# A change to a kernel

A Trainium2 kernel in raw Bass. Each change is traced through the code before it is run; then its result is given, and at the end why.

## The inputs

From the reference program:

~~~python
kernel_name = 'mk_seq_preln_d1_jaxref_r8_30298d'
_drawn_inputs = setup_inputs
def setup_inputs(seed: int=0):
    np.random.seed(seed)
    _w = jnp.asarray
    def _L0_attn_setup():
        import jax, jax.numpy as jnp
        import numpy as np
        D_MODEL = 128
        N_HEADS = 16
        D_HEAD = D_MODEL // N_HEADS
        B, L = (2, 256)
        key = jax.random.key(seed)
        ks = jax.random.split(key, 9)
        s = 1.0 / np.sqrt(D_MODEL)
        inp = {'x': jax.random.normal(ks[0], (B, L, D_MODEL), dtype=jnp.float32)}
        for i, name in enumerate(['wq', 'wk', 'wv', 'wo']):
            inp[name + '_w'] = jax.random.normal(ks[1 + 2 * i], (D_MODEL, D_MODEL), dtype=jnp.float32) * s
            inp[name + '_b'] = jax.random.normal(ks[2 + 2 * i], (D_MODEL,), dtype=jnp.float32) * 0.01
        return inp
    _L0_attn_in = _L0_attn_setup()
    def _L0_ffn_setup():
        import jax, jax.numpy as jnp
        import numpy as np
        NUM_EXPERTS = 8
        TOP_K = 2
        key = jax.random.key(seed)
        ks = jax.random.split(key, 6)
        B, S, D, H, E = (4, 128, 128, 256, NUM_EXPERTS)
        x = jax.random.normal(ks[0], (B, S, D), dtype=jnp.float32)
        Wg = jax.random.normal(ks[1], (D, E), dtype=jnp.float32) * 0.02
        W1 = jax.random.normal(ks[2], (E, D, H), dtype=jnp.float32) * 0.02
        b1 = jax.random.normal(ks[3], (E, H), dtype=jnp.float32) * 0.02
        W2 = jax.random.normal(ks[4], (E, H, D), dtype=jnp.float32) * 0.02
        b2 = jax.random.normal(ks[5], (E, D), dtype=jnp.float32) * 0.02
        return {'x': x, 'Wg': Wg, 'W1': W1, 'b1': b1, 'W2': W2, 'b2': b2}
    _L0_ffn_in = _L0_ffn_setup()
    _d = {'L0_attn_x': _L0_attn_in['x'], 'L0_attn_wq_w': _L0_attn_in['wq_w'], 'L0_attn_wq_b': _L0_attn_in['wq_b'], 'L0_attn_wk_w': _L0_attn_in['wk_w'], 'L0_attn_wk_b': _L0_attn_in['wk_b'], 'L0_attn_wv_w': _L0_attn_in['wv_w'], 'L0_attn_wv_b': _L0_attn_in['wv_b'], 'L0_attn_wo_w': _L0_attn_in['wo_w'], 'L0_attn_wo_b': _L0_attn_in['wo_b'], 'L0_ffn_Wg': _L0_ffn_in['Wg'], 'L0_ffn_W1': _L0_ffn_in['W1'], 'L0_ffn_b1': _L0_ffn_in['b1'], 'L0_ffn_W2': _L0_ffn_in['W2'], 'L0_ffn_b2': _L0_ffn_in['b2']}
    _x0 = _d['L0_attn_x']
    _d['L0_attn_x'] = jax.random.normal(jax.random.fold_in(jax.random.key(seed), 1), (8, 512, 128), dtype=_x0.dtype)
    del _x0
    return _d
def setup_inputs(seed=0):
    import zlib
    import numpy as np
    out = dict(_drawn_inputs(seed))
    spreads = {}
    factors = {'L0_attn_wq_b': 5.877,
     'L0_attn_wk_b': 8.0,
     'L0_attn_wv_b': 8.0,
     'L0_attn_wo_b': 200.0,
     'L0_ffn_Wg': 21.42,
     'L0_ffn_W1': 24.238,
     'L0_ffn_b1': 178.831,
     'L0_ffn_W2': 8.0,
     'L0_ffn_b2': 200.0}
    for name, (base, spread) in spreads.items():
        noise = np.random.default_rng([zlib.crc32(name.encode()), seed]).standard_normal(out[name].shape)
        drawn = base * np.exp(spread * noise) if base else spread * noise
        out[name] = jnp.asarray(drawn.astype(out[name].dtype))
    for name, factor in factors.items():
        out[name] = (out[name] * factor).astype(out[name].dtype)
    return out
~~~

## The kernel

This version passes the check below. Parts that the changes do not touch are left out, as marked.

~~~python
from contextlib import ExitStack
import concourse.bass as bass
from concourse import mybir
ALU = mybir.AluOpType
ACT = mybir.ActivationFunctionType
AX_X = mybir.AxisListType.X
F32 = mybir.dt.float32
BF16 = mybir.dt.bfloat16
I32 = mybir.dt.int32
U32 = mybir.dt.uint32
P = 128
HEADS = 16
DH = P // HEADS
EPS = 1e-5
def wait(eng, sem, value, most=None):
    if isinstance(value, int):
        value = value if most is None else min(value, most)
        if value <= 0:
            return
    eng.wait_ge(sem, value)
def tile_slots(stages, n_tiles):
    lags = [lag for lag, _ in stages]
    for s in range(min(lags), n_tiles + max(lags)):
        for lag, stage in stages:
            if 0 <= s - lag < n_tiles:
                stage(s - lag)
def preln_linear_attention_moe(nc, x, w_qkv, b_qkv, w_o, b_o, w_gate, w1, b1, w2, b2, out):
    B, L, D = x.shape
    E, _, H = w1.shape
    T = L // P
    N = B * T
    TOKENS = N * P
    HC = H // P
    OUTER = D * DH
    K = 2
    ROW = D + 2
    REGION = TOKENS + P
    PAD_BLOCK = E * REGION
    NOWHERE = K * TOKENS
    G = 16
    W = 4
    READ = 6
    STATE_AFTER = 7
    BLOCKS = (K * TOKENS + E * (P - 1)) // P
    RING = 4
    OUTER_RING = 4
    QKV_RING = 3 * T
    AHEAD = [range(0, T), range(T, 2 * T), range(2 * T, N)]
    assert D == P and T == 4 and H == HC * P
    with ExitStack() as ctx:
        def sb(name, shape, dt=F32):
            return ctx.enter_context(nc.sbuf_tensor(name, shape, dt))
        def sem(name):
            return ctx.enter_context(nc.semaphore(name))
        dispatched = nc.dram_tensor("dispatched", [PAD_BLOCK + P, ROW], F32, kind="Internal").ap()
        returned = nc.dram_tensor("returned", [K * TOKENS, D], F32, kind="Internal").ap()
        ident = sb("ident", [P, P])
        causal = sb("causal", [P, P])
        earlier = sb("earlier", [P, P], BF16)
        ones = sb("ones", [P, P], BF16)
        headmask = sb("headmask", [P, P])
        expert_no = sb("expert_no", [P, E])
        region_of = sb("region_of", [1, E])
        region_h = sb("region_h", [P, E], BF16)
        block_no = sb("block_no", [1, BLOCKS])
        block_row = sb("block_row", [1, BLOCKS])
        padding = sb("padding", [P, ROW])
# ... lines 68 to 77 left out
        w2_sb = sb("w2_sb", [P, HC, E * D])
        b2_bc = sb("b2_bc", [P, E * D])
        x_sb = sb("x_sb", [P, N * D])
# ... lines 81 to 87 left out
        back = sb("back", [P, N * K * D])
# ... lines 89 to 92 left out
        outer = sb("outer", [P, OUTER_RING, OUTER])
        state = sb("state", [P, T, D])
        prod = sb("prod", [P, 2, OUTER])
# ... lines 96 to 101 left out
        rows = sb("rows", [P, N, K, ROW])
# ... lines 103 to 111 left out
        picked = sb("picked", [P, B + 1, T + 1, E], BF16)
        place_of = sb("place_of", [P, T, K, E])
        slot = sb("slot", [P, N * K], I32)
        cnt_i = sb("cnt_i", [1, E], I32)
        end_row = sb("end_row", [1, E], I32)
        n_blocks = sb("n_blocks", [1, E])
        one_row = sb("one_row", [1, E])
        end_block = sb("end_block", [1, E])
        jump = sb("jump", [1, E])
        past = sb("past", [1, BLOCKS, E])
        skipped = sb("skipped", [1, BLOCKS, E])
        row_f = sb("row_f", [1, BLOCKS])
        expert_f = sb("expert_f", [1, BLOCKS])
        row_at = sb("row_at", [1, BLOCKS], I32)
        w1_at = sb("w1_at", [1, BLOCKS], I32)
        b1_at = sb("b1_at", [1, BLOCKS], I32)
        w2_at = sb("w2_at", [1, BLOCKS], I32)
        xt = sb("xt", [P, G, ROW])
        xT = sb("xT", [P, W, P])
        w1_of = sb("w1_of", [P, W, H])
        hT = sb("hT", [P, W, HC, P])
        yb = sb("yb", [P, 2, D])
        y_sb = sb("y_sb", [P, G, D])
        ps = ctx.enter_context(nc.psum_tensor("ps", [P, 8, 512], F32))
# ... lines 136 to 146 left out
        ps_cnt = ps[0:1, 7, P + T * E:P + T * E + E]
        ps_x = [ps[:, u, 0:P] for u in range(2)]
        ps_h = [ps[:, 2 + u, 0:H] for u in range(2)]
        ps_y = [ps[:, 4 + u, 0:D] for u in range(2)]
        passed, fills, ident_done, masks_done, ids_done, consts = (
            sem("passed"), sem("fills"), sem("ident_done"), sem("masks_done"), sem("ids_done"), sem("consts"))
        x_in = [sem(f"x_in{b}") for b in range(B)]
        w_qkv_in, w_o_in, w_g_in, w_ffn = sem("w_qkv_in"), sem("w_o_in"), sem("w_g_in"), sem("w_ffn")
# ... lines 155 to 159 left out
        outer_pool, outer_dve, run_done, kv_done, state_done = sem("outer_pool"), sem("outer_dve"), sem("run_done"), sem("kv_done"), sem("state_done")
        prod_done, o_done, oT_mm, oT_done = sem("prod_done"), sem("o_done"), sem("oT_mm"), sem("oT_done")
        att_mm, x2_done = sem("att_mm"), sem("x2_done")
# ... lines 163 to 167 left out
        chosen_done, pick_done, picked_done, before_done, place_mm = (
            sem("chosen_done"), sem("pick_done"), sem("picked_done"), sem("before_done"), sem("place_mm"))
        placeof_done, slot_done, dispatch_done = sem("placeof_done"), sem("slot_done"), sem("dispatch_done")
        cnt_mm, table_step, end_row_done, table_done, pads_done = sem("cnt_mm"), sem("table_step"), sem("end_row_done"), sem("table_done"), sem("pads_done")
        xt_in = [sem(f"xt_in{t}") for t in range(G)]
        TX_done, xT_done, w1_done, h_mm, hT_done, y_mm, yb_done, y_done = (
            sem("TX_done"), sem("xT_done"), sem("w1_done"), sem("h_mm"), sem("hT_done"), sem("y_mm"), sem("yb_done"), sem("y_done"))
# ... lines 175 to 178 left out
        def tile(g):
            return x_sb[:, g * P:(g + 1) * P]
        def states(g):
            return (T - 1) * (g // T) + g % T if g >= 0 else 0
        def returns(t):
            return (BLOCKS - t - 1) // G + 1
        def batches(g):
            return (g + 1) // T if g >= 0 else 0
        def heads(ap):
            return ap.rearrange("p (h a) -> p h a", h=HEADS)
        def bcast(ap):
            return ap.partition_broadcast(P)
# ... lines 191 to 193 left out
        N_FILLS = 6
        N_CONSTS = 8
        block = ctx.enter_context(nc.Block())
        def apart(eng):
            eng.sem_inc(passed, 1)
        def read(engine, numbers, most):
            return nc.values_load_multi_w_load_instructions(
                numbers, engines=[engine], min_val=0, max_val=most,
                skip_runtime_bounds_check_because="the table's steps bound them")[1]
        @block.sync
        def _(sp):
            def load_x(b):
                return sp.dma_start(x_sb[:, b * T * D:(b + 1) * T * D].rearrange("p (t d) -> p t d", t=T), x_t[b])
            load_x(0).then_inc(x_in[0], 16)
            sp.dma_start(wqkv_sb[:, :], w_qkv).then_inc(w_qkv_in, 16)
            load_x(1).then_inc(x_in[1], 16)
            sp.dma_start(wo_sb[:, :], w_o).then_inc(w_o_in, 16)
            for b in range(2, B):
                load_x(b).then_inc(x_in[b], 16)
            sp.dma_start(wg_sb[:, :], w_gate).then_inc(w_g_in, 16)
            sp.dma_start(w1_sb[:, :].rearrange("d (e h) -> d e h", e=E), w1.rearrange("e d h -> d e h")).then_inc(w_ffn, 16)
            sp.dma_start(b1_col[:, :], b1).then_inc(w_ffn, 16)
            for c in range(HC):
                sp.dma_start(w2_sb[:, c, :].rearrange("p (e d) -> p e d", e=E),
                             w2[:, c * P:(c + 1) * P, :].rearrange("e p d -> p e d")).then_inc(w_ffn, 16)
            sp.dma_start(b2_bc[:, :], bcast(b2)).then_inc(w_ffn, 16)
            sp.wait_ge(consts, N_CONSTS)
            sp.wait_ge(fills, N_FILLS)
            sp.dma_start(dispatched[PAD_BLOCK:PAD_BLOCK + P, :], padding[:, :]).then_inc(pads_done, 16)
            sp.wait_ge(end_row_done, 1)
            for row in read(mybir.EngineType.SP, end_row[0:1, 0:E], PAD_BLOCK):
                sp.dma_start(dispatched[bass.ds(row, P), :], padding[:, :]).then_inc(pads_done, 16)
            sp.wait_ge(table_done, 4)
            sp.wait_ge(pads_done, 16 * (E + 1))
            sp.wait_ge(dispatch_done, 16 * N * K)
            row_of = {}
            def load_block(n):
                if n % READ == 0:
                    row_of.update(enumerate(read(mybir.EngineType.SP, row_at[0:1, n:min(n + READ, BLOCKS)], PAD_BLOCK), n))
                wait(sp, return_done[n % G], 16 * (n // G))
                sp.dma_start(xt[:, n % G, :], dispatched[bass.ds(row_of[n], P), :]).then_inc(xt_in[n % G], 16)
            tile_slots([(0, load_block)], BLOCKS)
            for t in range(G):
                sp.wait_ge(return_done[t], 16 * returns(t))
            for b in range(B):
                sp.dma_start(back[:, b * T * K * D:(b + 1) * T * K * D].rearrange("p (t f) -> p t f", t=T),
                             back_t[b]).then_inc(back_in[b], 16)
            sp.wait_ge(stored, 16 * B)
        @block.gpsimd
        def _(pool):
# ... lines 244 to 281 left out
            def dispatch(g):
                wait(pool, slot_done, batches(g - g % T + T - 1))
                wait(pool, rows_done, g + 1)
                wait(pool, chosen_done, g + 1)
                apart(pool)
                for k in range(K):
                    pool.indirect_dma_start(
                        out=dispatched[:, :], out_offset=bass.IndirectOffsetOnAxis(ap=slot[:, g * K + k:g * K + k + 1], axis=0),
                        in_=rows[:, g, k, :], in_offset=None).then_inc(dispatch_done, 16)
            tile_slots([(16, dispatch), (0, outer_product)], N)
            def send_back(n):
                wait(pool, y_done, n + 1)
                apart(pool)
                pool.indirect_dma_start(
                    out=returned[:, :], out_offset=bass.IndirectOffsetOnAxis(ap=xt[:, n % G, D:D + 1].bitcast(I32), axis=0),
                    in_=y_sb[:, n % G, :], in_offset=None,
                    bounds_check=K * TOKENS - 1, oob_is_err=False).then_inc(return_done[n % G], 16)
            tile_slots([(0, send_back)], BLOCKS)
        @block.scalar
        def _(act):
# ... lines 302 to 308 left out
            def deviation1(n):
                own = AHEAD[n]
                act.wait_ge(stats_done, own.stop)
                act.activation(log1[:, own.start:own.stop], mv[:, own.start:own.stop, 1], ACT.Ln, bias=eps[:, 0:1]).then_inc(log1_done, 1)
                act.wait_ge(log1_done, n + 1)
                act.activation(norm[:, own.start:own.stop, 0], log1[:, own.start:own.stop], ACT.Exp, scale=-0.5).then_inc(rstd_done, 1)
# ... lines 315 to 378 left out
            def oT_out(g):
                wait(act, oT_mm, g + 1)
                wait(act, att_mm, g + 1 - RING)
                act.activation(oT[:, g % RING, :], ps_oT, ACT.Identity).then_inc(oT_done, 1)
            def xn2T_out(g):
                wait(act, T2_done, g + 1)
                wait(act, lg_mm, g + 1 - RING)
                act.activation(xn2T[:, g % RING, :], ps_T2, ACT.Identity).then_inc(xn2T_done, 1)
            deviation1(0)
            tile_slots([(10, mean2_out), (12, exponentials), (10, spread2_out), (0, qkv_out), (10, variance_log2), (11, xn2T_out), (10, scale2_out),
                        (-1, xnT_out), (10, shift2_out), (6, qT_out), (10, rows_out), (-2, normalize), (7, oT_out), (13, chosen),
                        (-2, deviations_ahead)], N)
            act.wait_ge(table_done, 3)
            act.wait_ge(w_ffn, (3 + HC) * 16)
            bias_at = {}
            def bias_registers(n):
                if n % READ == 0:
                    bias_at.update(enumerate(read(mybir.EngineType.Activation, b1_at[0:1, n:min(n + READ, BLOCKS)], (E - 1) * HC), n))
            def xT_out(n):
                wait(act, TX_done, n + 1)
                wait(act, h_mm, n + 1 - W)
                act.activation(xT[:, n % W, :], ps_x[n % 2], ACT.Identity).then_inc(xT_done, 1)
            def hT_out(n):
                wait(act, h_mm, n + 1)
                wait(act, y_mm, n + 1 - W)
                for c in range(HC):
                    act.activation(hT[:, n % W, c, :], ps_h[n % 2][:, c * P:(c + 1) * P], ACT.Relu,
                                   bias=b1_col[:, bass.ds(bias_at[n] + c, 1)]).then_inc(hT_done, 1)
            tile_slots([(1, xT_out), (3, hT_out), (-3, bias_registers)], BLOCKS)
            for b in range(B):
# ... lines 409 to 411 left out
        def _(dve):
# ... lines 413 to 537 left out
            dve.wait_ge(masks_done, 3)
            dve.wait_ge(consts, 4)
            dve.tensor_copy(ps_expert, expert_no[:, :]).then_inc(expert_done, 1)
            tile_slots([(5, add_residual), (9, softmax_end), (1, attend_sum), (8, softmax_start), (0, attend), (0, scales_ahead),
                        (9, places), (2, state_out), (-2, outer_product)], N)
            dve.wait_ge(consts, N_CONSTS)
            steps = 0
            def step(ins):
                nonlocal steps
                steps += 1
                ins.then_inc(table_step, 1)
                dve.wait_ge(table_step, steps)
            dve.wait_ge(cnt_mm, 1)
            dve.tensor_tensor(end_row[:, :], ps_cnt, region_of[0:1, :], ALU.add).then_inc(end_row_done, 1)
            step(dve.tensor_scalar(cnt_i[:, :], ps_cnt, float(P - 1), None, ALU.add))
            step(dve.tensor_scalar(cnt_i[:, :], cnt_i[:, :], P.bit_length() - 1, None, ALU.arith_shift_right))
            step(dve.tensor_copy(n_blocks[:, :], cnt_i[:, :]))
            step(dve.tensor_tensor_scan(end_block[:, :], one_row[:, :], n_blocks[:, :], 0.0, ALU.mult, ALU.add))
            dve.tensor_tensor(past[:, :, :], block_no[:, :].unsqueeze(2).to_broadcast([1, BLOCKS, E]),
                              end_block[:, :].unsqueeze(1).to_broadcast([1, BLOCKS, E]), ALU.is_ge).then_inc(table_step, 1)
            dve.tensor_scalar(jump[:, :], n_blocks[:, :], -float(P), float(REGION), ALU.mult, ALU.add).then_inc(table_step, 1)
            steps += 1
            dve.wait_ge(table_step, steps)
            dve.tensor_reduce(expert_f[:, :], past[:, :, :], AX_X, ALU.add).then_inc(table_step, 1)
            steps += 1
            dve.wait_ge(table_step, steps)
            dve.tensor_tensor(skipped[:, :, :], past[:, :, :], jump[:, :].unsqueeze(1).to_broadcast([1, BLOCKS, E]),
                              ALU.mult).then_inc(table_step, 1)
            steps += 1
            dve.wait_ge(table_step, steps)
            dve.tensor_scalar(w1_at[:, :], expert_f[:, :], float(E - 1), float(H), ALU.min, ALU.mult).then_inc(table_done, 1)
            dve.tensor_scalar(b1_at[:, :], expert_f[:, :], float(E - 1), float(HC), ALU.min, ALU.mult).then_inc(table_done, 1)
            dve.tensor_scalar(w2_at[:, :], expert_f[:, :], float(E - 1), float(D), ALU.min, ALU.mult).then_inc(table_done, 1)
            steps += 1
            dve.wait_ge(table_step, steps)
            step(dve.tensor_reduce(row_f[:, :], skipped[:, :, :], AX_X, ALU.add))
            step(dve.tensor_tensor(row_f[:, :], row_f[:, :], block_row[:, :], ALU.add))
            dve.tensor_scalar(row_at[:, :], row_f[:, :], float(PAD_BLOCK), None, ALU.min).then_inc(table_done, 1)
            dve.wait_ge(table_done, 3)
            dve.wait_ge(w_ffn, (3 + HC) * 16)
            w1_from, b2_from = {}, {}
            def registers(n):
                if n % READ == 0:
                    last = min(n + READ, BLOCKS)
                    w1_from.update(enumerate(read(mybir.EngineType.DVE, w1_at[0:1, n:last], (E - 1) * H), n))
                    b2_from.update(enumerate(read(mybir.EngineType.DVE, w2_at[0:1, n:last], (E - 1) * D), n))
            def w1_out(n):
                wait(dve, h_mm, n + 1 - W)
                dve.tensor_copy(w1_of[:, n % W, :], w1_sb[:, bass.ds(w1_from[n], H)]).then_inc(w1_done, 1)
            def y_out(n):
                wait(dve, y_mm, n + 1)
                wait(dve, y_done, n - 1)
                dve.tensor_tensor(yb[:, n % 2, :], ps_y[n % 2], b2_bc[:, bass.ds(b2_from[n], D)], ALU.add).then_inc(yb_done, 1)
            def y_weighted(n):
                wait(dve, yb_done, n + 1)
                wait(dve, return_done[n % G], 16 * (n // G))
                dve.tensor_scalar(y_sb[:, n % G, :], yb[:, n % 2, :], xt[:, n % G, D + 1:D + 2], None, ALU.mult).then_inc(y_done, 1)
            tile_slots([(5, y_out), (6, y_weighted), (0, w1_out), (-3, registers)], BLOCKS)
# ... lines 596 to 603 left out
        def _(pe):
# ... lines 605 to 643 left out
            def o_transposed(g):
# ... lines 645 to 649 left out
                if g % T:
                    wait(pe, state_done, states(g))
                    mm = pe.matmul(ps_oT, state[:, g % T, :], qT[:, g % T, :], start=False, stop=True)
                mm.then_inc(oT_mm, 1)
            def project_out(g):
                wait(pe, oT_done, g + 1)
                wait(pe, x2_done, g)
                if g == 0:
                    pe.wait_ge(w_o_in, 16)
                pe.matmul(ps_att, oT[:, g % RING, :], wo_sb[:, :], start=True, stop=False)
                pe.matmul(ps_att, ones[:, :], bias_parts[:, 3 * D:4 * D], start=False, stop=True).then_inc(att_mm, 1)
            def transpose2(g):
                wait(pe, rows_done, g + 1)
# ... lines 663 to 672 left out
            def rank(g):
# ... lines 674 to 689 left out
                pe.matmul(ps_place, ones[:, :], region_h[:, :].unsqueeze(1).to_broadcast([P, T, E]),
                          start=False, stop=True, skip_group_check=True).then_inc(place_mm, 1)
            pe.wait_ge(ident_done, 1)
            pe.wait_ge(w_qkv_in, 16)
            tile_slots([(3, running_sums), (11, gate), (5, q_transposed), (7, o_transposed), (5, sum_state), (-1, project),
                        (-2, transpose1), (10, transpose2), (7, project_out), (12, rank)], N)
            pe.wait_ge(before_done, B + 1)
            pe.wait_ge(placeof_done, B)
            pe.matmul(ps_cnt, ones[:, 0:1], picked[:, B, T, :], start=True, stop=True).then_inc(cnt_mm, 1)
            pe.wait_ge(table_done, 3)
            pe.wait_ge(w_ffn, (3 + HC) * 16)
            w2_from = {}
            def registers(n):
                if n % READ == 0:
                    w2_from.update(enumerate(read(mybir.EngineType.PE, w2_at[0:1, n:min(n + READ, BLOCKS)], (E - 1) * D), n))
            def transpose_x(n):
                pe.wait_ge(xt_in[n % G], 16 * (n // G + 1))
                wait(pe, xT_done, n - 1)
                pe.transpose(ps_x[n % 2], xt[:, n % G, 0:D], ident[:, :]).then_inc(TX_done, 1)
            def hidden(n):
                wait(pe, xT_done, n + 1)
                wait(pe, w1_done, n + 1)
                wait(pe, hT_done, HC * (n - 1))
                for c in range(HC):
                    mm = pe.matmul(ps_h[n % 2][:, c * P:(c + 1) * P], w1_of[:, n % W, c * P:(c + 1) * P], xT[:, n % W, :],
                                   start=True, stop=True)
                mm.then_inc(h_mm, 1)
            def output(n):
                wait(pe, hT_done, HC * (n + 1))
                wait(pe, yb_done, n - 1)
                for c in range(HC):
                    mm = pe.matmul(ps_y[n % 2], hT[:, n % W, c, :], w2_sb[:, c, bass.ds(w2_from[n], D)],
                                   start=(c == 0), stop=(c == HC - 1))
                mm.then_inc(y_mm, 1)
            tile_slots([(2, hidden), (0, transpose_x), (4, output), (-3, registers)], BLOCKS)
_OUT = (8, 512, 128)
def kernel(L0_attn_x, L0_attn_wq_w, L0_attn_wq_b, L0_attn_wk_w, L0_attn_wk_b, L0_attn_wv_w, L0_attn_wv_b,
# ... lines 727 to 744 left out
    args = {name: nc.dram_tensor(name, a.shape, mybir.dt.from_np(a.dtype), kind="ExternalInput").ap()
            for name, a in arrays.items()}
    out = nc.dram_tensor("out", _OUT, F32, kind="ExternalOutput").ap()
# ... lines 748 to 751 left out
~~~

## The check

Each version is built for the chip and then run in the instruction-level simulator with its race detector on. The run must end, and the outputs must be finite and agree with the reference within bounds. A version can fail by a data race, a semaphore race, a deadlock, NaN or inf, wrong values, a read of memory that it has not written, or a refusal by the build. The simulator fills memory that was never written with NaN and refuses most reads of bytes that still belong to an earlier tile.

## Change 1, to the kernel above

~~~diff
--- before.py
+++ after.py
@@ -39,9 +39,14 @@
     NOWHERE = K * TOKENS
     G = 16
     W = 4
-    READ = 6
+    READ = 8
     STATE_AFTER = 7
     BLOCKS = (K * TOKENS + E * (P - 1)) // P
+    EARLY = 5
+    FIRST = (K * EARLY * L - E * (P - 1)) // P
+    FIRST -= FIRST % READ
+    REST = BLOCKS - FIRST
+    STEPS = 2
     RING = 4
     OUTER_RING = 4
     QKV_RING = 3 * T
@@ -77,6 +82,9 @@
         b1_col = sb("b1_col", [P, E * HC])
         w2_sb = sb("w2_sb", [P, HC, E * D])
         b2_bc = sb("b2_bc", [P, E * D])
+        b2_high = sb("b2_high", [P, E * D], BF16)
+        b2_middle = sb("b2_middle", [P, E * D], BF16)
+        b2_parts = sb("b2_parts", [P, E * D], BF16)
         x_sb = sb("x_sb", [P, N * D])
         eps = sb("eps", [P, 1])
         first_log = sb("first_log", [P, 1])
@@ -90,9 +98,9 @@
         xnT = sb("xnT", [P, RING, P])
         qT = sb("qT", [P, T, P])
         qkv = sb("qkv", [P, QKV_RING, 3 * D])
-        outer = sb("outer", [P, OUTER_RING, OUTER])
+        outer = back[:, 0:OUTER_RING * OUTER].rearrange("p (r f) -> p r f", r=OUTER_RING)
         state = sb("state", [P, T, D])
-        prod = sb("prod", [P, 2, OUTER])
+        prod = back[:, OUTER_RING * OUTER:(OUTER_RING + 2) * OUTER].rearrange("p (r f) -> p r f", r=2)
         o_sb = sb("o_sb", [P, RING, D])
         oT = sb("oT", [P, RING, P])
         mean2 = sb("mean2", [P, N])
@@ -114,23 +122,29 @@
         slot = sb("slot", [P, N * K], I32)
         cnt_i = sb("cnt_i", [1, E], I32)
         end_row = sb("end_row", [1, E], I32)
+        one_row = sb("one_row", [1, E])
+        n_full = sb("n_full", [1, E])
+        end_full = sb("end_full", [1, E])
+        end_first = sb("end_first", [1, E + 1])
+        in_first = sb("in_first", [1, E + 1])
+        first_base = sb("first_base", [1, 1])
+        ahead = sb("ahead", [1, E])
         n_blocks = sb("n_blocks", [1, E])
-        one_row = sb("one_row", [1, E])
-        end_block = sb("end_block", [1, E])
-        jump = sb("jump", [1, E])
-        past = sb("past", [1, BLOCKS, E])
-        skipped = sb("skipped", [1, BLOCKS, E])
-        row_f = sb("row_f", [1, BLOCKS])
-        expert_f = sb("expert_f", [1, BLOCKS])
-        row_at = sb("row_at", [1, BLOCKS], I32)
-        w1_at = sb("w1_at", [1, BLOCKS], I32)
-        b1_at = sb("b1_at", [1, BLOCKS], I32)
-        w2_at = sb("w2_at", [1, BLOCKS], I32)
+        n_rest = sb("n_rest", [1, E])
+        end_rest = sb("end_rest", [1, E])
+        jump = [sb(f"jump{i}", [1, E]) for i in range(2)]
+        past = [sb(f"past{i}", [1, m, E]) for i, m in enumerate((FIRST, REST))]
+        skipped = [sb(f"skipped{i}", [1, m, E]) for i, m in enumerate((FIRST, REST))]
+        row_f = [sb(f"row_f{i}", [1, m]) for i, m in enumerate((FIRST, REST))]
+        expert_f = [sb(f"expert_f{i}", [1, m]) for i, m in enumerate((FIRST, REST))]
+        row_at = [sb(f"row_at{i}", [1, m], I32) for i, m in enumerate((FIRST, REST))]
+        w1_at = [sb(f"w1_at{i}", [1, m], I32) for i, m in enumerate((FIRST, REST))]
+        b1_at = [sb(f"b1_at{i}", [1, m], I32) for i, m in enumerate((FIRST, REST))]
+        w2_at = [sb(f"w2_at{i}", [1, m], I32) for i, m in enumerate((FIRST, REST))]
         xt = sb("xt", [P, G, ROW])
         xT = sb("xT", [P, W, P])
         w1_of = sb("w1_of", [P, W, H])
         hT = sb("hT", [P, W, HC, P])
-        yb = sb("yb", [P, 2, D])
         y_sb = sb("y_sb", [P, G, D])
         ps = ctx.enter_context(nc.psum_tensor("ps", [P, 8, 512], F32))
         ps_run = [ps[:, 2:4, :], ps[:, 4:6, :]]
@@ -145,9 +159,9 @@
         ps_att = ps[:, 7, 0:P]
         ps_place = ps[:, 7, P:P + T * E].rearrange("p (t e) -> p t e", t=T)
         ps_cnt = ps[0:1, 7, P + T * E:P + T * E + E]
-        ps_x = [ps[:, u, 0:P] for u in range(2)]
-        ps_h = [ps[:, 2 + u, 0:H] for u in range(2)]
-        ps_y = [ps[:, 4 + u, 0:D] for u in range(2)]
+        ps_x = ps[:, 2, 0:P]
+        ps_h = [ps[:, 3 + u, 0:H] for u in range(2)]
+        ps_y = ps[:, 5, 0:D]
         passed, fills, ident_done, masks_done, ids_done, consts = (
             sem("passed"), sem("fills"), sem("ident_done"), sem("masks_done"), sem("ids_done"), sem("consts"))
         x_in = [sem(f"x_in{b}") for b in range(B)]
@@ -167,11 +181,13 @@
         expert_done, grec_done, top_done, topi_done = sem("expert_done"), sem("grec_done"), sem("top_done"), sem("topi_done")
         chosen_done, pick_done, picked_done, before_done, place_mm = (
             sem("chosen_done"), sem("pick_done"), sem("picked_done"), sem("before_done"), sem("place_mm"))
-        placeof_done, slot_done, dispatch_done = sem("placeof_done"), sem("slot_done"), sem("dispatch_done")
-        cnt_mm, table_step, end_row_done, table_done, pads_done = sem("cnt_mm"), sem("table_step"), sem("end_row_done"), sem("table_done"), sem("pads_done")
+        placeof_done, slot_done, dispatch_first, dispatch_rest = sem("placeof_done"), sem("slot_done"), sem("dispatch_first"), sem("dispatch_rest")
+        cnt_mm, cnt_read, table_step, end_row_done, pads_done = sem("cnt_mm"), sem("cnt_read"), sem("table_step"), sem("end_row_done"), sem("pads_done")
+        table_done = [sem("first_table_done"), sem("rest_table_done")]
+        b2_in, b2_step, b2_done = sem("b2_in"), sem("b2_step"), sem("b2_done")
         xt_in = [sem(f"xt_in{t}") for t in range(G)]
-        TX_done, xT_done, w1_done, h_mm, hT_done, y_mm, yb_done, y_done = (
-            sem("TX_done"), sem("xT_done"), sem("w1_done"), sem("h_mm"), sem("hT_done"), sem("y_mm"), sem("yb_done"), sem("y_done"))
+        TX_done, xT_done, w1_done, h_mm, hT_done, y_mm, y_done = (
+            sem("TX_done"), sem("xT_done"), sem("w1_done"), sem("h_mm"), sem("hT_done"), sem("y_mm"), sem("y_done"))
         return_done = [sem(f"return_done{t}") for t in range(G)]
         back_in = [sem(f"back_in{b}") for b in range(B)]
         first_added, both_added = sem("first_added"), sem("both_added")
@@ -200,6 +216,14 @@
             return nc.values_load_multi_w_load_instructions(
                 numbers, engines=[engine], min_val=0, max_val=most,
                 skip_runtime_bounds_check_because="the table's steps bound them")[1]
+        def block_step(stages, k):
+            for lag, stage in stages:
+                if 0 <= k - lag < BLOCKS:
+                    stage(k - lag)
+        def numbers(table, n):
+            part, at = (0, n) if n < FIRST else (1, n - FIRST)
+            last = min(at + READ, (FIRST, REST)[part])
+            return part, table[part][0:1, at:last]
         @block.sync
         def _(sp):
             def load_x(b):
@@ -216,23 +240,29 @@
             for c in range(HC):
                 sp.dma_start(w2_sb[:, c, :].rearrange("p (e d) -> p e d", e=E),
                              w2[:, c * P:(c + 1) * P, :].rearrange("e p d -> p e d")).then_inc(w_ffn, 16)
-            sp.dma_start(b2_bc[:, :], bcast(b2)).then_inc(w_ffn, 16)
+            sp.dma_start(b2_bc[:, :], bcast(b2)).then_inc(b2_in, 16)
             sp.wait_ge(consts, N_CONSTS)
             sp.wait_ge(fills, N_FILLS)
             sp.dma_start(dispatched[PAD_BLOCK:PAD_BLOCK + P, :], padding[:, :]).then_inc(pads_done, 16)
-            sp.wait_ge(end_row_done, 1)
-            for row in read(mybir.EngineType.SP, end_row[0:1, 0:E], PAD_BLOCK):
-                sp.dma_start(dispatched[bass.ds(row, P), :], padding[:, :]).then_inc(pads_done, 16)
-            sp.wait_ge(table_done, 4)
-            sp.wait_ge(pads_done, 16 * (E + 1))
-            sp.wait_ge(dispatch_done, 16 * N * K)
             row_of = {}
             def load_block(n):
+                if n == FIRST:
+                    sp.wait_ge(end_row_done, 1)
+                    for row in read(mybir.EngineType.SP, end_row[0:1, 0:E], PAD_BLOCK):
+                        sp.dma_start(dispatched[bass.ds(row, P), :], padding[:, :]).then_inc(pads_done, 16)
                 if n % READ == 0:
-                    row_of.update(enumerate(read(mybir.EngineType.SP, row_at[0:1, n:min(n + READ, BLOCKS)], PAD_BLOCK), n))
+                    part, at = numbers(row_at, n)
+                    sp.wait_ge(table_done[part], 4)
+                    row_of.update(enumerate(read(mybir.EngineType.SP, at, PAD_BLOCK), n))
+                if n == 0:
+                    sp.wait_ge(dispatch_first, 16 * K * T * EARLY)
+                if n == FIRST:
+                    sp.wait_ge(pads_done, 16 * (E + 1))
+                    sp.wait_ge(dispatch_rest, 16 * K * (N - T * EARLY))
                 wait(sp, return_done[n % G], 16 * (n // G))
                 sp.dma_start(xt[:, n % G, :], dispatched[bass.ds(row_of[n], P), :]).then_inc(xt_in[n % G], 16)
-            tile_slots([(0, load_block)], BLOCKS)
+            for n in range(BLOCKS):
+                load_block(n)
             for t in range(G):
                 sp.wait_ge(return_done[t], 16 * returns(t))
             for b in range(B):
@@ -287,8 +317,27 @@
                 for k in range(K):
                     pool.indirect_dma_start(
                         out=dispatched[:, :], out_offset=bass.IndirectOffsetOnAxis(ap=slot[:, g * K + k:g * K + k + 1], axis=0),
-                        in_=rows[:, g, k, :], in_offset=None).then_inc(dispatch_done, 16)
-            tile_slots([(16, dispatch), (0, outer_product)], N)
+                        in_=rows[:, g, k, :], in_offset=None).then_inc(dispatch_first if g < T * EARLY else dispatch_rest, 16)
+            def b2_split(g):
+                if g == 3:
+                    pool.wait_ge(b2_in, 16)
+                    pool.memset(b2_parts[:, :], 0.0).then_inc(b2_step, 1)
+                    pool.tensor_copy(b2_high[:, :], b2_bc[:, :]).then_inc(b2_step, 1)
+                elif g == 5:
+                    pool.wait_ge(b2_step, 2)
+                    pool.tensor_tensor(b2_bc[:, :], b2_bc[:, :], b2_high[:, :], ALU.subtract).then_inc(b2_step, 1)
+                elif g == 7:
+                    pool.wait_ge(b2_step, 3)
+                    pool.tensor_copy(b2_middle[:, :], b2_bc[:, :]).then_inc(b2_step, 1)
+                elif g == 9:
+                    pool.wait_ge(b2_step, 4)
+                    pool.wait_ge(outer_pool, 5)
+                    pool.tensor_copy(b2_parts[0:1, :], b2_high[0:1, :]).then_inc(b2_done, 1)
+                    pool.wait_ge(b2_done, 1)
+                    pool.tensor_copy(b2_parts[32:33, :], b2_middle[32:33, :]).then_inc(b2_done, 1)
+                    pool.wait_ge(b2_done, 2)
+                    pool.tensor_tensor(b2_parts[64:65, :], b2_bc[64:65, :], b2_middle[64:65, :], ALU.subtract).then_inc(b2_done, 1)
+                    pool.wait_ge(b2_done, 3)
             def send_back(n):
                 wait(pool, y_done, n + 1)
                 apart(pool)
@@ -296,7 +345,19 @@
                     out=returned[:, :], out_offset=bass.IndirectOffsetOnAxis(ap=xt[:, n % G, D:D + 1].bitcast(I32), axis=0),
                     in_=y_sb[:, n % G, :], in_offset=None,
                     bounds_check=K * TOKENS - 1, oob_is_err=False).then_inc(return_done[n % G], 16)
-            tile_slots([(0, send_back)], BLOCKS)
+            sent = 0
+            for s in range(N + 16):
+                if s >= 16:
+                    dispatch(s - 16)
+                if s < N:
+                    outer_product(s)
+                    b2_split(s)
+                more = 2 if s == T * (EARLY + 1) + 15 else 1 if s >= T * (EARLY + 1) + 16 else 0
+                for _ in range(more):
+                    send_back(sent)
+                    sent += 1
+            for n in range(sent, BLOCKS):
+                send_back(n)
         @block.scalar
         def _(act):
             act.wait_ge(bias_step, 1)
@@ -384,27 +445,40 @@
                 wait(act, T2_done, g + 1)
                 wait(act, lg_mm, g + 1 - RING)
                 act.activation(xn2T[:, g % RING, :], ps_T2, ACT.Identity).then_inc(xn2T_done, 1)
-            deviation1(0)
-            tile_slots([(10, mean2_out), (12, exponentials), (10, spread2_out), (0, qkv_out), (10, variance_log2), (11, xn2T_out), (10, scale2_out),
-                        (-1, xnT_out), (10, shift2_out), (6, qT_out), (10, rows_out), (-2, normalize), (7, oT_out), (13, chosen),
-                        (-2, deviations_ahead)], N)
-            act.wait_ge(table_done, 3)
-            act.wait_ge(w_ffn, (3 + HC) * 16)
             bias_at = {}
             def bias_registers(n):
                 if n % READ == 0:
-                    bias_at.update(enumerate(read(mybir.EngineType.Activation, b1_at[0:1, n:min(n + READ, BLOCKS)], (E - 1) * HC), n))
+                    part, at = numbers(b1_at, n)
+                    act.wait_ge(table_done[part], 3)
+                    bias_at.update(enumerate(read(mybir.EngineType.Activation, at, (E - 1) * HC), n))
             def xT_out(n):
                 wait(act, TX_done, n + 1)
                 wait(act, h_mm, n + 1 - W)
-                act.activation(xT[:, n % W, :], ps_x[n % 2], ACT.Identity).then_inc(xT_done, 1)
+                act.activation(xT[:, n % W, :], ps_x, ACT.Identity).then_inc(xT_done, 1)
             def hT_out(n):
                 wait(act, h_mm, n + 1)
                 wait(act, y_mm, n + 1 - W)
+                if n == 0:
+                    act.wait_ge(w_ffn, (2 + HC) * 16)
                 for c in range(HC):
                     act.activation(hT[:, n % W, c, :], ps_h[n % 2][:, c * P:(c + 1) * P], ACT.Relu,
                                    bias=b1_col[:, bass.ds(bias_at[n] + c, 1)]).then_inc(hT_done, 1)
-            tile_slots([(1, xT_out), (3, hT_out), (-3, bias_registers)], BLOCKS)
+            block_stages = [(1, xT_out), (3, hT_out), (-3, bias_registers)]
+            tile_stages = [(10, mean2_out), (12, exponentials), (10, spread2_out), (0, qkv_out), (10, variance_log2), (11, xn2T_out), (10, scale2_out),
+                           (-1, xnT_out), (10, shift2_out), (6, qT_out), (10, rows_out), (-2, normalize), (7, oT_out), (13, chosen),
+                           (-2, deviations_ahead)]
+            deviation1(0)
+            k = -3
+            for s in range(-2, N + 13):
+                for lag, stage in tile_stages:
+                    if 0 <= s - lag < N:
+                        stage(s - lag)
+                if s >= N + 4:
+                    for _ in range(STEPS):
+                        block_step(block_stages, k)
+                        k += 1
+            for k in range(k, BLOCKS + 3):
+                block_step(block_stages, k)
             for b in range(B):
                 act.wait_ge(both_added, b + 1)
                 act.dma_start(out_t[b], x_sb[:, b * T * D:(b + 1) * T * D].rearrange("p (t d) -> p t d", t=T)).then_inc(stored, 16)
@@ -538,61 +612,98 @@
             dve.wait_ge(masks_done, 3)
             dve.wait_ge(consts, 4)
             dve.tensor_copy(ps_expert, expert_no[:, :]).then_inc(expert_done, 1)
-            tile_slots([(5, add_residual), (9, softmax_end), (1, attend_sum), (8, softmax_start), (0, attend), (0, scales_ahead),
-                        (9, places), (2, state_out), (-2, outer_product)], N)
-            dve.wait_ge(consts, N_CONSTS)
             steps = 0
             def step(ins):
                 nonlocal steps
                 steps += 1
                 ins.then_inc(table_step, 1)
                 dve.wait_ge(table_step, steps)
-            dve.wait_ge(cnt_mm, 1)
-            dve.tensor_tensor(end_row[:, :], ps_cnt, region_of[0:1, :], ALU.add).then_inc(end_row_done, 1)
-            step(dve.tensor_scalar(cnt_i[:, :], ps_cnt, float(P - 1), None, ALU.add))
-            step(dve.tensor_scalar(cnt_i[:, :], cnt_i[:, :], P.bit_length() - 1, None, ALU.arith_shift_right))
-            step(dve.tensor_copy(n_blocks[:, :], cnt_i[:, :]))
-            step(dve.tensor_tensor_scan(end_block[:, :], one_row[:, :], n_blocks[:, :], 0.0, ALU.mult, ALU.add))
-            dve.tensor_tensor(past[:, :, :], block_no[:, :].unsqueeze(2).to_broadcast([1, BLOCKS, E]),
-                              end_block[:, :].unsqueeze(1).to_broadcast([1, BLOCKS, E]), ALU.is_ge).then_inc(table_step, 1)
-            dve.tensor_scalar(jump[:, :], n_blocks[:, :], -float(P), float(REGION), ALU.mult, ALU.add).then_inc(table_step, 1)
-            steps += 1
-            dve.wait_ge(table_step, steps)
-            dve.tensor_reduce(expert_f[:, :], past[:, :, :], AX_X, ALU.add).then_inc(table_step, 1)
-            steps += 1
-            dve.wait_ge(table_step, steps)
-            dve.tensor_tensor(skipped[:, :, :], past[:, :, :], jump[:, :].unsqueeze(1).to_broadcast([1, BLOCKS, E]),
-                              ALU.mult).then_inc(table_step, 1)
-            steps += 1
-            dve.wait_ge(table_step, steps)
-            dve.tensor_scalar(w1_at[:, :], expert_f[:, :], float(E - 1), float(H), ALU.min, ALU.mult).then_inc(table_done, 1)
-            dve.tensor_scalar(b1_at[:, :], expert_f[:, :], float(E - 1), float(HC), ALU.min, ALU.mult).then_inc(table_done, 1)
-            dve.tensor_scalar(w2_at[:, :], expert_f[:, :], float(E - 1), float(D), ALU.min, ALU.mult).then_inc(table_done, 1)
-            steps += 1
-            dve.wait_ge(table_step, steps)
-            step(dve.tensor_reduce(row_f[:, :], skipped[:, :, :], AX_X, ALU.add))
-            step(dve.tensor_tensor(row_f[:, :], row_f[:, :], block_row[:, :], ALU.add))
-            dve.tensor_scalar(row_at[:, :], row_f[:, :], float(PAD_BLOCK), None, ALU.min).then_inc(table_done, 1)
-            dve.wait_ge(table_done, 3)
-            dve.wait_ge(w_ffn, (3 + HC) * 16)
-            w1_from, b2_from = {}, {}
+            def experts_of(i):
+                dve.tensor_scalar(w1_at[i][:, :], expert_f[i][:, :], float(E - 1), float(H), ALU.min, ALU.mult).then_inc(table_done[i], 1)
+                dve.tensor_scalar(b1_at[i][:, :], expert_f[i][:, :], float(E - 1), float(HC), ALU.min, ALU.mult).then_inc(table_done[i], 1)
+                dve.tensor_scalar(w2_at[i][:, :], expert_f[i][:, :], float(E - 1), float(D), ALU.min, ALU.mult).then_inc(table_done[i], 1)
+            def blocks_of(i, m, ends):
+                step(dve.tensor_tensor(past[i][:, :, :], block_no[:, 0:m].unsqueeze(2).to_broadcast([1, m, E]),
+                                       ends[:, :].unsqueeze(1).to_broadcast([1, m, E]), ALU.is_ge))
+                step(dve.tensor_reduce(expert_f[i][:, :], past[i][:, :, :], AX_X, ALU.add))
+                experts_of(i)
+                step(dve.tensor_tensor(skipped[i][:, :, :], past[i][:, :, :], jump[i][:, :].unsqueeze(1).to_broadcast([1, m, E]),
+                                       ALU.mult))
+                step(dve.tensor_reduce(row_f[i][:, :], skipped[i][:, :, :], AX_X, ALU.add))
+            def count_first():
+                dve.wait_ge(cnt_mm, 1)
+                dve.tensor_copy(cnt_i[:, :], ps_cnt).then_inc(cnt_read, 1)
+            def first_table():
+                dve.wait_ge(consts, N_CONSTS)
+                dve.wait_ge(cnt_read, 1)
+                step(dve.tensor_scalar(cnt_i[:, :], cnt_i[:, :], P.bit_length() - 1, None, ALU.arith_shift_right))
+                step(dve.tensor_copy(n_full[:, :], cnt_i[:, :]))
+                step(dve.tensor_tensor_scan(end_full[:, :], one_row[:, :], n_full[:, :], 0.0, ALU.mult, ALU.add))
+                step(dve.tensor_scalar(jump[0][:, :], n_full[:, :], -float(P), float(REGION), ALU.mult, ALU.add))
+                blocks_of(0, FIRST, end_full)
+                step(dve.tensor_tensor(row_f[0][:, :], row_f[0][:, :], block_row[:, 0:FIRST], ALU.add))
+                dve.tensor_scalar(row_at[0][:, :], row_f[0][:, :], float(PAD_BLOCK), None, ALU.min).then_inc(table_done[0], 1)
+            def left_by_first():
+                step(dve.memset(end_first[:, 0:1], 0.0))
+                step(dve.memset(in_first[:, E:E + 1], 0.0))
+                step(dve.tensor_scalar(end_first[:, 1:E + 1], end_full[:, :], float(FIRST), None, ALU.min))
+                step(dve.tensor_tensor(in_first[:, 0:E], end_first[:, 1:E + 1], end_first[:, 0:E], ALU.subtract))
+                step(dve.tensor_tensor(ahead[:, :], in_first[:, 1:E + 1], in_first[:, 0:E], ALU.subtract))
+                step(dve.tensor_scalar(ahead[:, :], ahead[:, :], float(P), float(REGION), ALU.mult, ALU.add))
+                step(dve.tensor_scalar(first_base[:, :], in_first[:, 0:1], float(P), None, ALU.mult))
+            def rest_table():
+                dve.wait_ge(cnt_mm, 2)
+                dve.tensor_tensor(end_row[:, :], ps_cnt, region_of[0:1, :], ALU.add).then_inc(end_row_done, 1)
+                step(dve.tensor_scalar(cnt_i[:, :], ps_cnt, float(P - 1), None, ALU.add))
+                step(dve.tensor_scalar(cnt_i[:, :], cnt_i[:, :], P.bit_length() - 1, None, ALU.arith_shift_right))
+                step(dve.tensor_copy(n_blocks[:, :], cnt_i[:, :]))
+                step(dve.tensor_tensor(n_rest[:, :], n_blocks[:, :], in_first[:, 0:E], ALU.subtract))
+                step(dve.tensor_tensor_scan(end_rest[:, :], one_row[:, :], n_rest[:, :], 0.0, ALU.mult, ALU.add))
+                step(dve.scalar_tensor_tensor(out=jump[1][:, :], in0=n_rest[:, :], scalar=-float(P), in1=ahead[:, :],
+                                              op0=ALU.mult, op1=ALU.add))
+                blocks_of(1, REST, end_rest)
+                step(dve.scalar_tensor_tensor(out=row_f[1][:, :], in0=row_f[1][:, :], scalar=first_base[:, 0:1], in1=block_row[:, 0:REST],
+                                              op0=ALU.add, op1=ALU.add))
+                dve.tensor_scalar(row_at[1][:, :], row_f[1][:, :], float(PAD_BLOCK), None, ALU.min).then_inc(table_done[1], 1)
+            w1_from = {}
             def registers(n):
                 if n % READ == 0:
-                    last = min(n + READ, BLOCKS)
-                    w1_from.update(enumerate(read(mybir.EngineType.DVE, w1_at[0:1, n:last], (E - 1) * H), n))
-                    b2_from.update(enumerate(read(mybir.EngineType.DVE, w2_at[0:1, n:last], (E - 1) * D), n))
+                    part, at = numbers(w1_at, n)
+                    dve.wait_ge(table_done[part], 3)
+                    w1_from.update(enumerate(read(mybir.EngineType.DVE, at, (E - 1) * H), n))
             def w1_out(n):
+                if n == 0:
+                    dve.wait_ge(w_ffn, (2 + HC) * 16)
                 wait(dve, h_mm, n + 1 - W)
                 dve.tensor_copy(w1_of[:, n % W, :], w1_sb[:, bass.ds(w1_from[n], H)]).then_inc(w1_done, 1)
-            def y_out(n):
+            def y_weighted(n):
                 wait(dve, y_mm, n + 1)
-                wait(dve, y_done, n - 1)
-                dve.tensor_tensor(yb[:, n % 2, :], ps_y[n % 2], b2_bc[:, bass.ds(b2_from[n], D)], ALU.add).then_inc(yb_done, 1)
-            def y_weighted(n):
-                wait(dve, yb_done, n + 1)
                 wait(dve, return_done[n % G], 16 * (n // G))
-                dve.tensor_scalar(y_sb[:, n % G, :], yb[:, n % 2, :], xt[:, n % G, D + 1:D + 2], None, ALU.mult).then_inc(y_done, 1)
-            tile_slots([(5, y_out), (6, y_weighted), (0, w1_out), (-3, registers)], BLOCKS)
+                dve.tensor_scalar(y_sb[:, n % G, :], ps_y, xt[:, n % G, D + 1:D + 2], None, ALU.mult).then_inc(y_done, 1)
+            block_stages = [(5, y_weighted), (0, w1_out), (-3, registers)]
+            tile_stages = [(5, add_residual), (9, softmax_end), (1, attend_sum), (8, softmax_start), (0, attend), (0, scales_ahead),
+                           (9, places), (2, state_out), (-2, outer_product)]
+            k = -3
+            for s in range(-2, N + 9):
+                if s == N:
+                    count_first()
+                for lag, stage in tile_stages:
+                    if 0 <= s - lag < N:
+                        stage(s - lag)
+                if s == N:
+                    first_table()
+                elif s == N + 3:
+                    left_by_first()
+                if s > N:
+                    for _ in range(STEPS):
+                        block_step(block_stages, k)
+                        k += 1
+            for _ in range(2 * STEPS):
+                block_step(block_stages, k)
+                k += 1
+            rest_table()
+            for k in range(k, BLOCKS + 5):
+                block_step(block_stages, k)
             for b in range(B):
                 x2_b = x_sb[:, b * T * D:(b + 1) * T * D].rearrange("p (t d) -> p t d", t=T)
                 y_b = back[:, b * T * K * D:(b + 1) * T * K * D].rearrange("p (t k d) -> p t k d", t=T, k=K)
@@ -654,6 +765,8 @@
             def project_out(g):
                 wait(pe, oT_done, g + 1)
                 wait(pe, x2_done, g)
+                if g == N - T:
+                    pe.wait_ge(cnt_read, 1)
                 if g == 0:
                     pe.wait_ge(w_o_in, 16)
                 pe.matmul(ps_att, oT[:, g % RING, :], wo_sb[:, :], start=True, stop=False)
@@ -691,21 +804,22 @@
                           start=False, stop=True, skip_group_check=True).then_inc(place_mm, 1)
             pe.wait_ge(ident_done, 1)
             pe.wait_ge(w_qkv_in, 16)
-            tile_slots([(3, running_sums), (11, gate), (5, q_transposed), (7, o_transposed), (5, sum_state), (-1, project),
-                        (-2, transpose1), (10, transpose2), (7, project_out), (12, rank)], N)
-            pe.wait_ge(before_done, B + 1)
-            pe.wait_ge(placeof_done, B)
-            pe.matmul(ps_cnt, ones[:, 0:1], picked[:, B, T, :], start=True, stop=True).then_inc(cnt_mm, 1)
-            pe.wait_ge(table_done, 3)
-            pe.wait_ge(w_ffn, (3 + HC) * 16)
+            def count(b):
+                pe.wait_ge(before_done, b + 1)
+                pe.wait_ge(placeof_done, b)
+                pe.matmul(ps_cnt, ones[:, 0:1], picked[:, b, T, :], start=True, stop=True).then_inc(cnt_mm, 1)
             w2_from = {}
             def registers(n):
                 if n % READ == 0:
-                    w2_from.update(enumerate(read(mybir.EngineType.PE, w2_at[0:1, n:min(n + READ, BLOCKS)], (E - 1) * D), n))
+                    part, at = numbers(w2_at, n)
+                    pe.wait_ge(table_done[part], 3)
+                    w2_from.update(enumerate(read(mybir.EngineType.PE, at, (E - 1) * D), n))
             def transpose_x(n):
+                if n == 0:
+                    pe.wait_ge(prod_done, N)
                 pe.wait_ge(xt_in[n % G], 16 * (n // G + 1))
-                wait(pe, xT_done, n - 1)
-                pe.transpose(ps_x[n % 2], xt[:, n % G, 0:D], ident[:, :]).then_inc(TX_done, 1)
+                wait(pe, xT_done, n)
+                pe.transpose(ps_x, xt[:, n % G, 0:D], ident[:, :]).then_inc(TX_done, 1)
             def hidden(n):
                 wait(pe, xT_done, n + 1)
                 wait(pe, w1_done, n + 1)
@@ -715,13 +829,35 @@
                                    start=True, stop=True)
                 mm.then_inc(h_mm, 1)
             def output(n):
+                if n == 0:
+                    pe.wait_ge(w_ffn, (2 + HC) * 16)
+                    pe.wait_ge(b2_done, 3)
                 wait(pe, hT_done, HC * (n + 1))
-                wait(pe, yb_done, n - 1)
+                wait(pe, y_done, n)
                 for c in range(HC):
-                    mm = pe.matmul(ps_y[n % 2], hT[:, n % W, c, :], w2_sb[:, c, bass.ds(w2_from[n], D)],
-                                   start=(c == 0), stop=(c == HC - 1))
-                mm.then_inc(y_mm, 1)
-            tile_slots([(2, hidden), (0, transpose_x), (4, output), (-3, registers)], BLOCKS)
+                    pe.matmul(ps_y, hT[:, n % W, c, :], w2_sb[:, c, bass.ds(w2_from[n], D)], start=(c == 0), stop=False)
+                pe.matmul(ps_y, ones[:, :], b2_parts[:, bass.ds(w2_from[n], D)], start=False, stop=True).then_inc(y_mm, 1)
+            block_stages = [(2, hidden), (0, transpose_x), (4, output), (-3, registers)]
+            tile_stages = [(3, running_sums), (11, gate), (5, q_transposed), (7, o_transposed), (5, sum_state), (-1, project),
+                           (-2, transpose1), (10, transpose2), (7, project_out), (12, rank)]
+            k = -3
+            for s in range(-2, N + 12):
+                if s == N + 3:
+                    pe.wait_ge(x2_done, N - T)
+                    count(EARLY)
+                for lag, stage in tile_stages:
+                    if 0 <= s - lag < N:
+                        stage(s - lag)
+                if s >= N + 4:
+                    for _ in range(STEPS):
+                        block_step(block_stages, k)
+                        k += 1
+            for _ in range(STEPS):
+                block_step(block_stages, k)
+                k += 1
+            count(B)
+            for k in range(k, BLOCKS + 4):
+                block_step(block_stages, k)
 _OUT = (8, 512, 128)
 def kernel(L0_attn_x, L0_attn_wq_w, L0_attn_wq_b, L0_attn_wk_w, L0_attn_wk_b, L0_attn_wv_w, L0_attn_wv_b,
            L0_attn_wo_w, L0_attn_wo_b, L0_ffn_Wg, L0_ffn_W1, L0_ffn_b1, L0_ffn_W2, L0_ffn_b2):
~~~

### Trace

1. Diff in order.
   - Constants: `READ` 6→8, new `EARLY`, `FIRST`, `REST`, `STEPS`.
   - SBUF: three b2 tensors are new. `outer` and `prod` become views of `back`. The tables are split in two, and `yb` goes.
   - PSUM: `ps_x` is bank 2 only, `ps_h` is banks 3 and 4, `ps_y` is bank 5.
   - Semaphores: `dispatch_done` and `table_done` are split. `cnt_read`, `b2_in`, `b2_step` and `b2_done` are new. `yb_done` goes.
   - SP: `load_block` takes over the table, pad and dispatch waits.
   - Pool: b2 is split into bf16 parts, and `send_back` is interleaved with dispatch.
   - ACT: block stages are merged into the tile loop from s = N+4.
   - DVE: `count_first`, `first_table`, `left_by_first` and `rest_table` are added, with block stages after s = N.
   - PE: `count(EARLY)` at s = N+3, a `cnt_read` wait in `project_out`, a bias matmul in `output`, and `count(B)` later.

2. Numbers. B=8, L=512, T=4, N=32, TOKENS=4096, E=8, K=2. BLOCKS = (8192+1016)//128 = 71. FIRST = (5120-1016)//128 = 32, and 32 % 8 = 0, so FIRST stays 32 and REST = 39. Do five batches always fill 32 full blocks? They hold 5120 rows, of which at most 8·127 = 1016 lie outside full blocks, leaving at least 4104 rows, more than 32·128 = 4096. The first part therefore has no padded block. Reads at n = 0, 8, 16, 24 use part 0; n = 32, 40, ..., 64 use part 1, the last with 7 entries.

3. View of `back`: OUTER = 128·8 = 1024, and 6·1024 = 6144 of 32·2·128 = 8192 columns. Does the final load of `back` overwrite live data? SP waits for every `return_done`. That follows `y_done`, then `y_mm`, and PE's `transpose_x(0)` waits `prod_done` N. DVE's own reads of `prod` precede its last `y_weighted`. The overlay closes on those waits.

4. Dispatch counts: g < 20 gives 20·2·16 = 640 on `dispatch_first`, and SP waits 16·2·4·5 = 640. The rest is 12·2·16 = 384, equal to 16·2·(32-20). The early loads read only full blocks below every pad row of their own expert's region, and later dispatches write later ranks. The counts agree.

5. b2 split on Pool: at g=3 two increments bring `b2_step` to 2; g=5 waits 2 and makes 3; g=7 waits 3 and makes 4; g=9 waits 4. `b2_parts` is zeroed whole, then rows 0, 32 and 64 are filled, so `ones` sums high, middle and low on every output partition. Each step waits on its producer, which the Trainium skill asks for between Q7 cores only when partitions cross. How often `outer_pool` increments is in `outer_product`, which is left out. `output(0)` waits `b2_done` 3. The value stays near fp32.

6. PSUM for blocks: does one `ps_x` bank suffice? `transpose_x(n)` waits `xT_done` n, and `output(n)` waits `y_done` n, each covering the previous reader. `hidden(n)` waits `hT_done` 2(n-1) for its alternate bank. Banks 2 to 5 belong to `ps_run` earlier; `prod_done` N gates `transpose_x(0)`, and `hidden` follows it.

7. Bank 7 holds `ps_att`, `ps_place` and `ps_cnt`. PE's new `count(EARLY)` therefore waits on the readers of its neighbours:
   `if s == N + 3: pe.wait_ge(x2_done, N - T); count(EARLY)`.
   The value is `x2_done >= 28`. `project_out(g)` has lag 7, so before s=35 PE has issued `project_out(27)` at s=34, and `att_mm` can reach 28. Next, `count(5)` waits `before_done` 6 and `placeof_done` 5, then issues the matmul that gives `cnt_mm` its first increment. No other line increments `cnt_mm` before `count(B)`, and that comes later in PE's stream.

8. What does DVE do meanwhile? Its loop runs `range(-2, N + 9)`. The first thing at s = N = 32 is
   `if s == N: count_first()`,
   before the `for lag, stage in tile_stages` loop of that slot. `count_first` begins with `dve.wait_ge(cnt_mm, 1)`.
   `add_residual` has lag 5. At s=31 it handles tile 26; tile 27 is handled at s=32, inside the stage loop, after `count_first`.

9. What is `x2_done` when DVE reaches `count_first`? The body of `add_residual` is left out, so its increments must be bounded from printed waits. `project_out(g)` overwrites the single `ps_att` and guards it with only `wait(pe, x2_done, g)`. That guards the reads of tiles 0 to g-1 exactly if one increment comes per tile, after its read. With more than one per tile the guard would pass before tile g-1 was read; with fewer, `project_out` would stall. So DVE's stages through s=31 yield tiles 0 to 26, and `x2_done` = 27.

10. Follow both engines:
    - DVE, s=32: waits `cnt_mm >= 1`, with `add_residual(27)` behind it.
    - PE, s=35: waits `x2_done >= 28`, with the first `count` matmul behind it.
    PE needs tile 27's residual, which sits behind DVE's wait; DVE needs the matmul, which sits behind PE's wait. Could another engine deliver the 28th increment? `add_residual` is listed only in DVE's stages, and the printed ACT and Pool lines do not increment `x2_done`. Could PE reach `count` by another route? Its loop has no branch around the wait. The streams run in order and a blocked wait blocks everything behind it, so slot drift cannot help.

11. Is the slot of PE's `count` perhaps reached before the wait matters? No: 28 is an absolute value, and 27 is the most DVE can supply. `project_out(28)`, with its `cnt_read` wait, comes after `count` and is not part of the cycle. `places` for batch 4 ends at DVE slot 28 (tile 19, lag 9), so `placeof_done` 5 is not the obstacle.

12. Remaining places, briefly. `left_by_first` reads `end_full` and fills `end_first` and `in_first` with a step wait after each. `rest_table` waits `cnt_mm` 2 and subtracts the blocks already taken. The shared `block_no[:, 0:m]` covers 39 entries. The `start=True` of `count` clears bits in bank 7 for the first quadrant only. At s=35 it falls between PE stages, and whether a rank group is open there rests on left-out lines of `rank`. None of these comes before the cycle.

13. Weighing: the cycle between `dve.wait_ge(cnt_mm, 1)` and `pe.wait_ge(x2_done, N - T)` is met on every schedule, before any block table exists. Its one hidden premise is one `x2_done` increment per tile from `add_residual`, which the guard in `project_out` supports. The forecast is that the run stops with DVE and PE waiting on each other.

Verdict before the run: it deadlocks (chance of passing: 6 in 100).

### Result

The version deadlocked.

~~~text
DeadlockException: Deadlock detected!
simulate(): machine quiescent with 7 timeline(s) still parked — deadlock:
  Core 0: PE waits for DVE, DVE waits for PE.
  Core 0: PE is stuck at I-6800 (EventSemaphore, just before kernel.py:810): x2_done (Sem145) is 27 and must be >= 28. DVE I-4667 (TensorTensor, kernel.py:516) would add 1, but comes 1 instruction after I-4665, where DVE is stuck; 4 more instructions would add to it.
  Core 0: DVE is stuck at I-4665 (TensorCopy, kernel.py:635): cnt_mm (Sem172) is 0 and must be >= 1. PE I-6801 (Matmult, kernel.py:810) would add 1, but comes 1 instruction after I-6800, where PE is stuck; 1 more instruction would add to it.
  Core 0: ACT is stuck at I-2439 (EventSemaphore, just before kernel.py:443): oT_mm (Sem142) is 28 and must be >= 29. PE I-6815 (Matmult, kernel.py:760) would add 1, but comes 9 instructions after I-6800, where PE is stuck; 3 more instructions would add to it.
  Core 0: PL is stuck at I-1010 (EventSemaphore, just before kernel.py:318): slot_done (Sem169) is 5 and must be >= 6. DVE I-4704 (TensorReduce, kernel.py:594) would add 1, but comes 25 instructions after I-4665, where DVE is stuck; 2 more instructions would add to it.
  Core 0: SP is stuck at I-80 (TensorLoad, kernel.py:216): first_table_done (Sem177) is 0 and must be >= 4. DVE I-4722 (TensorScalarPtr, kernel.py:622) would add 1, but comes 35 instructions after I-4665, where DVE is stuck; 3 more instructions would add to it.
~~~

## Trying a fix

Steps 8 to 10 found this fault: DVE I-4665 is count_first's copy, waiting for cnt_mm 1, and PE I-6800 is the wait for x2_done 28, which stands at 27. The 28th comes from add_residual(27), behind I-4665. It must run first, with project_out(28) still released before places(23).

~~~diff
--- before.py
+++ after.py
@@ -686,9 +686,9 @@
             k = -3
             for s in range(-2, N + 9):
-                if s == N:
-                    count_first()
                 for lag, stage in tile_stages:
                     if 0 <= s - lag < N:
                         stage(s - lag)
+                    if s == N and stage is add_residual:
+                        count_first()
                 if s == N:
                     first_table()
~~~

add_residual(27) needs only the att_mm that PE issued at slot 34, so x2_done reaches 28, count(EARLY) runs and cnt_read releases project_out(28). Waiting until after places(23) would likely close a new cycle through rank(23). Bank 7 stays guarded. From there the block stages of PE, ACT and DVE interleave without a cycle by slot count. The main risk is a fault hidden so far, in left-out PSUM layouts or the second table. Chance of passing: 73 in 100.

The patched version passed the check.

The run confirms that the cycle is gone and that nothing behind it fails in the simulator; the patched version was not run on a chip. The patch cures the fault: tile 27's increment now precedes the count wait. It gives up no part of the change. "`add_residual(27)` needs only the `att_mm`" guessed at that stage's left-out body, and "Bank 7 stays guarded" rested partly on left-out readers.

## Why change 1 failed

The deciding rule is that each engine takes its own stream in order, so a wait placed ahead of an increment that the other engine needs first can never be met. Before the change both sides of the count stood after the tile loops: every `add_residual` preceded DVE's wait for `cnt_mm`, and PE's count matmul had no `x2_done` wait of its own. A chip would hang too, since the Trainium skill, in "Debugging Trainium Hangs", names an unsatisfiable set of semaphore waits as a cause of hangs (not run).

The trace in hindsight. Steps 7 to 10 decided it, and they hold. Step 9 rested on the left-out body of `add_residual`, inferred from the guard in `project_out`; the message's "would add 1" supports one increment per tile. Step 3's question about the overlay on `back` was closed partly by left-out lines. The patched version settles step 5's doubt about `outer_pool` and step 12's about an open group in bank 7, for the simulator only.

To carry over. When work is pulled into a software-pipelined loop, write for each engine the slot and the position within the slot of every new wait. Check that the increment it needs does not sit, directly or through other engines, behind a wait for something that the first engine does only later in its own stream, in that slot or in any later one.
